# A change to a kernel

A Trainium2 kernel in Tile. Each change is traced through the code before it is run; then its result is given, and at the end why.

## The inputs

The reference program's inputs, by name, type and shape:

~~~text
L0_attn_a_x: float32 [16, 256, 128]
L0_attn_a_w_in: float32 [384, 128]
L0_attn_a_b_in: float32 [384]
L0_attn_a_w_out: float32 [128, 128]
L0_attn_a_b_out: float32 [128]
L0_attn_b_W_x: float32 [128, 96]
L0_attn_b_W_dt: float32 [64, 128]
L0_attn_b_b_dt: float32 [128]
L0_attn_b_A_log: float32 [128, 16]
L0_attn_b_D: float32 [128]
L0_attn_b_W_out: float32 [128, 128]
L0_attn_b_b_out: float32 [128]
L0_ffn_gate_w: float32 [128, 8]
L0_ffn_w1: float32 [8, 128, 512]
L0_ffn_w2: float32 [8, 512, 128]
~~~

## The kernel

This version passes the check below. Lines that stand in the diff are not repeated here, as marked.

~~~python
from contextlib import ExitStack
import concourse.bass as bass
import concourse.tile as tile
from concourse import mybir
from concourse.bass import ts
from concourse.masks import make_identity
from concourse._compat import with_exitstack
F32 = mybir.dt.float32
BF16 = mybir.dt.bfloat16
I32 = mybir.dt.int32
U32 = mybir.dt.uint32
AF = mybir.ActivationFunctionType
ALU = mybir.AluOpType
AX = mybir.AxisListType
PSUM = bass.MemoryType.PSUM
P = 128
L = 256
TB = 512
NSEQ = TB // L
NTT = TB // P
NGR = 2
SL = 256
BIG = 3.0e38
RSQRT = float(0x5F3759DF)
@with_exitstack
def tile_layers(
    ctx: ExitStack,
    tc: tile.TileContext,
    xT: bass.AP,
    wvT: bass.AP,
    bv: bass.AP,
    woT: bass.AP,
    bo: bass.AP,
    w_x: bass.AP,
    w_dt: bass.AP,
    b_dt: bass.AP,
    a_log: bass.AP,
    d_skip: bass.AP,
    w_so: bass.AP,
    b_so: bass.AP,
    gate_w: bass.AP,
    w1: bass.AP,
    w2: bass.AP,
    outT: bass.AP,
):
    nc = tc.nc
    NTOK = xT.shape[1]
    NE, _, FF = w1.shape
    NFC = FF // P
    R = w_dt.shape[0]
    NS = a_log.shape[1]
    GT = NTOK // NGR
    GB = GT // TB
# ... lines 54 to 87 stand in the diff
    bdt_s = load("bdt_s", [P, 1], b_dt, nc.scalar)
    na_s = load("na_s", [P, NS], a_log, nc.scalar)
    dsk_s = load("dsk_s", [P, 1], d_skip, nc.scalar)
    wso_s = load("wso_s", [P, P], w_so, nc.scalar)
# ... lines 92 to 106 stand in the diff
        channel_multiplier=-1,
    )
    rank = const.tile([P, GN, NE], F32, tag="rank", name="rank")
    for e in range(NE):
        nc.gpsimd.memset(rank[:, :, e : e + 1], float(NE - e))
    tcarry = filled("tcarry", [P, NE, GN], 1.0)
    nc.gpsimd.memset(tcarry[:, :, 0:1], 0.0)
    tileno = const.tile([1, NJ, NE], F32, tag="tileno", name="tileno")
    nc.gpsimd.iota(
# ... lines 116 to 153 stand in the diff
    nc.vector.tensor_copy(bow, bo_s.to_broadcast([P, P]))
    matmul(pb[:, 0:P], bvw, wo_s, True, False)
    matmul(pb[:, 0:P], bow, ident, False, True)
# ... lines 157 to 175 stand in the diff
        )
        for _ in range(3):
# ... lines 178 to 241 stand in the diff
        ohs, tops = [], []
        for i in range(2):
            top, at, oh = small(f"top{i}", 1), small(f"at{i}", 1), small(f"oh{i}")
            nc.vector.tensor_reduce(top, lg, AX.X, ALU.max)
            nc.vector.tensor_tensor(oh, lg, wide(top), ALU.is_equal)
            nc.vector.tensor_tensor(oh, oh, rank, ALU.mult)
            nc.vector.tensor_reduce(at, oh, AX.X, ALU.max)
            nc.vector.tensor_tensor(oh, rank, wide(at), ALU.is_equal)
            if i == 0:
                rest = small("rest")
                nc.vector.scalar_tensor_tensor(rest, oh, -BIG, lg, ALU.mult, ALU.add)
                lg = rest
            ohs.append(oh)
# ... lines 255 to 265 stand in the diff
            cum.rearrange("p e t -> p (e t)"), tcarry.rearrange("p e t -> p (e t)"),
            tot.rearrange("p e t -> p (e t)"), 0.0, ALU.mult, ALU.add,
        )
        ni = by_expert("ni", 1, I32)
        nc.vector.tensor_scalar(ni, cum[:, :, GN - 1 : GN], float(SL - 1), None, ALU.add)
        nc.vector.tensor_scalar(ni, ni, 8, None, ALU.arith_shift_right)
        nt, ends = by_expert("nt", 1), by_expert("ends", 1)
        nc.vector.tensor_copy(nt, ni)
        nc.vector.tensor_tensor_scan(
# ... lines 275 to 329 stand in the diff
            e = nc.sync.value_load(s["eji"][0:1, j : j + 1], min_val=0, max_val=NE - 1)
            w1t = fp.tile([P, FF], F32, tag="w1t", name=f"w1t{n}")
            nc.sync.dma_start(out=w1t, in_=w1[bass.ds(e, 1)].rearrange("o d f -> d (o f)"))
            w2t = fp.tile([P, NFC, P], F32, tag="w2t", name=f"w2t{n}")
# ... lines 334 to 542 stand in the diff
    from concourse.bass_utils import run_bass_kernel_spmd
    a = {k.removeprefix("L0_"): np.asarray(v) for k, v in inputs.items()}
    x = a["attn_a_x"]
    b, l, d = x.shape
    heads = 16
    wv = a["attn_a_w_in"].reshape(heads, 3, d // heads, d)[:, 2].reshape(d, d)
    bv = a["attn_a_b_in"].reshape(heads, 3, d // heads)[:, 2].reshape(d, 1)
    laid = {
        "xT": x.reshape(b * l, d).T,
        "wvT": wv.T,
        "bv": bv,
        "woT": a["attn_a_w_out"].T,
        "bo": a["attn_a_b_out"].reshape(d, 1),
        "w_x": a["attn_b_W_x"],
        "w_dt": a["attn_b_W_dt"],
        "b_dt": a["attn_b_b_dt"].reshape(d, 1),
        "a_log": a["attn_b_A_log"],
        "d_skip": a["attn_b_D"].reshape(d, 1),
        "w_so": a["attn_b_W_out"],
        "b_so": a["attn_b_b_out"].reshape(d, 1),
        "gate_w": a["ffn_gate_w"],
        "w1": a["ffn_w1"],
        "w2": a["ffn_w2"],
    }
    nc = bacc.Bacc("TRN2", target_bir_lowering=False, num_devices=1)
    arrays, args = {}, []
    for name, v in laid.items():
        v = np.ascontiguousarray(v)
        arrays[f"in_{name}"] = v
        args.append(
            nc.dram_tensor(f"in_{name}", v.shape, mybir.dt.from_np(v.dtype), kind="ExternalInput").ap()
        )
    args.append(nc.dram_tensor("out_T", (d, b * l), F32, kind="ExternalOutput").ap())
    with tile.TileContext(nc) as tc:
        tile_layers(tc, *args)
    r = run_bass_kernel_spmd(nc, [arrays], core_ids=[0])
    return np.ascontiguousarray(r.results[0]["out_T"].T).reshape(b, l, d)
~~~

## The check

Each version is built for the chip and then run in the instruction-level simulator with its race detector on. The run must end, and the outputs must be finite and agree with the reference within bounds. A version can fail by a data race, a semaphore race, a deadlock, NaN or inf, wrong values, a read of memory that it has not written, or a refusal by the build. The simulator fills memory that was never written with NaN and refuses most reads of bytes that still belong to an earlier tile. Tile gives a tile its slot at its first write; tiles of one tag take their slots in the order in which the code first writes them, while other ready work may be reordered; a deadlock over slots is found when the kernel is built.

## Change 1, to the kernel above

~~~diff
--- before.py
+++ after.py
@@ -54,34 +54,32 @@
     GN = GT // P
     NJ = (2 * GT + NE * (SL - 1)) // SL
     SC = SL // P
+    W = P + 1
+    NSL = NJ * SL
     const = ctx.enter_context(tc.tile_pool(name="const", bufs=1))
     res = ctx.enter_context(tc.tile_pool(name="res", bufs=2))
     wk = ctx.enter_context(tc.tile_pool(name="wk", bufs=2))
-    sm = ctx.enter_context(tc.tile_pool(name="sm", bufs=1))
+    sm = ctx.enter_context(tc.tile_pool(name="sm", bufs=2))
     fp = ctx.enter_context(tc.tile_pool(name="fp", bufs=3))
     sp = ctx.enter_context(tc.tile_pool(name="sp", bufs=2))
-    ps_h = ctx.enter_context(tc.tile_pool(name="ps_h", bufs=2, space=PSUM))
-    ps_y = ctx.enter_context(tc.tile_pool(name="ps_y", bufs=1, space=PSUM))
-    ps_t = ctx.enter_context(tc.tile_pool(name="ps_t", bufs=2, space=PSUM))
-    ps_b = ctx.enter_context(tc.tile_pool(name="ps_b", bufs=2, space=PSUM))
-    ps_s = ctx.enter_context(tc.tile_pool(name="ps_s", bufs=1, space=PSUM))
+    ps = ctx.enter_context(tc.tile_pool(name="ps", bufs=1, space=PSUM))
     def matmul(out, lhsT, rhs, start=True, stop=True):
         nc.tensor.matmul(out=out, lhsT=lhsT, rhs=rhs, start=start, stop=stop)
-    def bank(pool, tag, name, shape=(P, TB)):
-        return pool.tile(list(shape), F32, tag=tag, name=name)
+    def bank(tag, name, shape=(P, TB)):
+        return ps.tile(list(shape), F32, tag=tag, name=name)
     def load(name, shape, src, engine):
         t = const.tile(shape, F32, tag=name, name=name)
         engine.dma_start(out=t, in_=src)
         return t
+    def load_x(b):
+        t = wk.tile([P, TB], F32, tag="xT", name=f"xT_{b}", bufs=4)
+        nc.sync.dma_start(out=t, in_=xT[:, ts(b, TB)])
+        return t
     wv_s = load("wv_s", [P, P], wvT, nc.scalar)
     wo_s = load("wo_s", [P, P], woT, nc.scalar)
+    xT_s = {b: load_x(b) for b in range(4)}
     bv_s = load("bv_s", [P, 1], bv, nc.scalar)
     bo_s = load("bo_s", [P, 1], bo, nc.scalar)
-    xT_s = []
-    for b in range(NTOK // TB):
-        t = wk.tile([P, TB], F32, tag="xT", name=f"xT_{b}", bufs=3)
-        nc.sync.dma_start(out=t, in_=xT[:, ts(b, TB)])
-        xT_s.append(t)
     gw_s = load("gw_s", [P, NE], gate_w, nc.scalar)
     wx_s = load("wx_s", [P, R + 2 * NS], w_x, nc.scalar)
     wdt_s = load("wdt_s", [R, P], w_dt, nc.scalar)
@@ -92,15 +90,17 @@
     bso_s = load("bso_s", [P, 1], b_so, nc.scalar)
     ident = const.tile([P, P], F32, tag="ident", name="ident")
     make_identity(nc, ident)
-    def filled(name, shape, value, dtype=F32, engine=None):
+    def filled(name, shape, value, dtype=F32):
         t = const.tile(shape, dtype, tag=name, name=name)
-        (engine or nc.gpsimd).memset(t, value)
+        nc.gpsimd.memset(t, value)
         return t
-    one_c = filled("one_c", [P, 1], 1.0)
-    lneps = filled("lneps", [P, 1], 13.815510557964274)
-    ones_l = filled("ones_l", [P, L], 1.0)
+    ones_d = filled("ones_d", [P, P], 1.0 / P)
+    blank = filled("blank", [P, SC, W], 0.0)
+    nc.gpsimd.iota(
+        blank[:, :, P : P + 1].bitcast(U32), pattern=[[1, SC], [0, 1]], base=2 * GT,
+        channel_multiplier=SC,
+    )
     onesb = filled("onesb", [P, P], 1.0, BF16)
-    ones_d = filled("ones_d", [P, P], 1.0 / P)
     before = const.tile([P, P], BF16, tag="before", name="before")
     nc.gpsimd.affine_select(
         out=before, in_=onesb, pattern=[[1, P]], compare_op=ALU.is_gt, fill=0.0, base=0,
@@ -116,38 +116,42 @@
         tileno, pattern=[[1, NJ], [0, NE]], base=0, channel_multiplier=0,
         allow_small_or_imprecise_dtypes=True,
     )
-    sel = const.tile([96, 2 * NS, P], BF16, tag="sel", name="sel")
-    for q in range(3):
-        nc.vector.tensor_copy(
-            sel[32 * q : 32 * q + 32],
-            ident[:32, :32].unsqueeze(2).to_broadcast([32, 2 * NS, P]),
+    goal = const.tile([P, 2, GN], U32, tag="goal", name="goal")
+    nc.gpsimd.iota(goal, pattern=[[1, 2], [2 * P, GN]], base=0, channel_multiplier=2)
+    one_c = filled("one_c", [P, 1], 1.0)
+    lneps = filled("lneps", [P, 1], 13.815510557964274)
+    ones_l = filled("ones_l", [P, L], 1.0)
+    decay = []
+    for i in range(2):
+        t = const.tile([P, 2, NSEQ, L], F32, tag=f"decay{i}", name=f"decay{i}")
+        nc.gpsimd.memset(t[:, :, :, 0:1], 0.0)
+        decay.append(t)
+    slots = [
+        [tc.dram_tile([NSL, W], F32, name=f"slots{k}_{g}") for k in range(2)] for g in range(NGR)
+    ]
+    ys = [tc.dram_tile([2 * GT + SL, P], F32, name=f"ys_{g}") for g in range(NGR)]
+    def clear(g, k):
+        nc.sync.dma_start(
+            out=slots[g][k - 1].rearrange("(j p c) w -> p j (c w)", p=P, c=SC),
+            in_=blank.rearrange("p c w -> p (c w)").unsqueeze(1).to_broadcast([P, NJ, SC * W]),
         )
-    ZW = NJ * SC * P // 16
-    zero = filled("zero", [P, ZW], 0.0)
-    slots, yslots = [], []
-    for g in range(NGR):
-        s = tc.dram_tile([NJ * SL, P], F32, name=f"slots_{g}")
-        view = s.rearrange("(p r) d -> p (r d)", p=P)
-        for k in range(16):
-            nc.gpsimd.dma_start(out=view[:, ts(k, ZW)], in_=zero)
-        slots.append(s)
-        yslots.append(tc.dram_tile([NJ * SL, P], F32, name=f"yslots_{g}"))
-    pt = bank(ps_t, "t", "wvt_p")
+    clear(0, 1)
+    pt = bank("t", "wvt_p")
     nc.tensor.transpose(pt[:, 0:P], wv_s, ident)
     wv_t = wk.tile([P, P], F32, tag="wtmp", name="wv_t")
     nc.vector.tensor_copy(wv_t, pt[:, 0:P])
-    pw = bank(ps_t, "t", "watt_p")
+    pw = bank("h", "watt_p")
     matmul(pw[:, 0:P], wv_t, wo_s)
     wvo = wk.tile([P, P], F32, tag="wtmp", name="wvo")
     nc.vector.tensor_copy(wvo, pw[:, 0:P])
     centre = wk.tile([P, P], F32, tag="wtmp", name="centre")
-    nc.vector.tensor_tensor(centre, ident, ones_d, ALU.subtract)
-    pw = bank(ps_t, "t", "wcen_p")
+    nc.gpsimd.tensor_tensor(centre, ident, ones_d, ALU.subtract)
+    pw = bank("t", "wcen_p")
     matmul(pw[:, 0:P], centre, wvo)
     iw = const.tile([P, 2, P], F32, tag="iw", name="iw")
-    nc.vector.tensor_copy(iw[:, 0, :], ident)
+    nc.gpsimd.tensor_copy(iw[:, 0, :], ident)
     nc.vector.tensor_copy(iw[:, 1, :], pw[:, 0:P])
-    pb = bank(ps_t, "t", "batt_p")
+    pb = bank("h", "batt_p")
     bvw = wk.tile([P, P], F32, tag="wtmp", name="bvw")
     nc.vector.tensor_copy(bvw, bv_s.to_broadcast([P, P]))
     bow = wk.tile([P, P], F32, tag="wtmp", name="bow")
@@ -157,19 +161,20 @@
     batt = const.tile([P, P], F32, tag="batt", name="batt")
     nc.vector.tensor_copy(batt, pb[:, 0:P])
     st = [dict() for _ in range(NGR)]
-    def rows(g, tag, bufs=None):
-        return res.tile([P, GN, P], F32, tag=tag, name=f"{tag}_{g}", bufs=bufs)
+    for g in range(NGR):
+        st[g]["x"] = res.tile([P, GN, P], F32, tag="x", name=f"x_{g}")
+        st[g]["stats"] = res.tile([P, GN, 6], F32, tag="stats", name=f"stats_{g}")
+    def rows(tag, name):
+        return res.tile([P, GN, P], F32, tag=tag, name=name, bufs=3)
     def rstd_of(stats, n, name):
-        def small(tag, dtype=F32):
-            return sm.tile([P, n], dtype, tag=f"{tag}{n}", name=f"{tag}_{name}", bufs=2)
-        mean, d, m2, v = small("mean"), small("dif"), small("m2"), small("var")
-        nc.vector.tensor_tensor(mean, stats[:, :, 1], stats[:, :, 4], ALU.add)
-        nc.vector.tensor_scalar(mean, mean, 0.5, None, ALU.mult)
+        def small(tag):
+            return sm.tile([P, n], F32, tag=f"{tag}{n}", name=f"{tag}_{name}")
+        mean, d, v = small("mean"), small("dif"), small("var")
         nc.vector.tensor_tensor(d, stats[:, :, 1], stats[:, :, 4], ALU.subtract)
-        nc.vector.tensor_tensor(m2, stats[:, :, 2], stats[:, :, 5], ALU.add)
+        nc.vector.tensor_tensor(v, stats[:, :, 2], stats[:, :, 5], ALU.add)
         nc.vector.scalar_tensor_tensor(d, d, 0.25, d, ALU.mult, ALU.mult)
-        nc.vector.tensor_scalar(m2, m2, 1.0 / P, 1e-5, ALU.mult, ALU.add)
-        nc.vector.tensor_tensor(v, m2, d, ALU.add)
+        nc.vector.tensor_scalar(v, v, 1.0 / P, 1e-5, ALU.mult, ALU.add)
+        nc.vector.tensor_tensor(v, v, d, ALU.add)
         r, t = small("rstd"), small("rt")
         nc.vector.tensor_scalar(
             r.bitcast(I32), v.bitcast(I32), -0.5, RSQRT, ALU.mult, ALU.add
@@ -178,64 +183,80 @@
             nc.vector.tensor_tensor(t, r, r, ALU.mult)
             nc.vector.scalar_tensor_tensor(t, t, -0.5, v, ALU.mult, ALU.mult)
             nc.vector.scalar_tensor_tensor(r, t, 1.5, r, ALU.add, ALU.mult)
-        return mean, r
-    def normalize(out, x, stats, lo, n, name):
+        nc.vector.tensor_tensor(mean, stats[:, :, 1], stats[:, :, 4], ALU.add)
+        nc.vector.scalar_tensor_tensor(mean, mean, -0.5, r, ALU.mult, ALU.mult)
+        return r, mean
+    def statistics(g, lo, n):
         for t in range(lo, lo + n):
-            nc.vector.bn_stats(out=stats[:, t, :], in_=x[:, t, :])
-        mean, r = rstd_of(stats[:, lo : lo + n, :], n, name)
+            nc.vector.bn_stats(out=st[g]["stats"][:, t, :], in_=st[g]["x"][:, t, :])
+    def normalize(out, g, lo, n, r, m):
         for t in range(n):
-            nc.vector.tensor_scalar(
-                out[:, lo + t, :], x[:, lo + t, :], mean[:, t : t + 1], r[:, t : t + 1],
-                ALU.subtract, ALU.mult,
+            nc.scalar.activation(
+                out[:, t, :], st[g]["x"][:, lo + t, :], AF.Identity,
+                bias=m[:, t : t + 1], scale=r[:, t : t + 1],
             )
-    def transposed(x, lo, name):
-        pt = bank(ps_t, "t", name)
+    def transposed(x, lo, tag, name):
+        pt = bank(tag, name)
         for t in range(NTT):
             nc.tensor.transpose(pt[:, ts(t, P)], x[:, lo + t, :], ident)
         return pt
-    def attention(g, b):
+    def attention(g, half):
         s = st[g]
-        if b == 0:
-            s["x"], s["xn"] = rows(g, "x"), rows(g, "xn")
-            s["stats"] = res.tile([P, GN, 6], F32, tag="stats", name=f"stats_{g}")
-        xt = xT_s[g * GB + b]
+        n = 2 * NTT
+        lo = half * n
         pas = []
-        for k in range(NTT // 2):
-            pa = bank(ps_h, "h", f"pa_{g}_{b}_{k}", [P, 2, 2, P])
-            for i in range(2):
-                matmul(pa[:, i], xt[:, ts(2 * k + i, P)], iw)
+        for i in range(2):
+            b = g * GB + 2 * half + i
+            if b + 4 < NTOK // TB and b not in xT_s:
+                xT_s[b] = load_x(b)
+            xt = xT_s.pop(b)
+            pa = bank("BC"[i], f"pa_{b}", [P, NTT, 2, P])
+            for t in range(NTT):
+                matmul(pa[:, t], xt[:, ts(t, P)], iw)
             pas.append(pa)
-        sts = sm.tile([P, NTT, 6], F32, tag="sts", name=f"sts_{g}_{b}", bufs=2)
-        for t in range(NTT):
-            nc.vector.bn_stats(out=sts[:, t, :], in_=pas[t // 2][:, t % 2, 0, :])
-        _, r = rstd_of(sts, NTT, f"a{g}_{b}")
-        lo = b * NTT
-        for t in range(NTT):
-            x = s["x"][:, lo + t, :]
+            if b + 4 < NTOK // TB:
+                xT_s[b + 4] = load_x(b + 4)
+        yield
+        sts = sm.tile([P, n, 6], F32, tag="sts", name=f"sts_{g}_{half}")
+        for t in range(n):
+            nc.vector.bn_stats(out=sts[:, t, :], in_=pas[t // NTT][:, t % NTT, 0, :])
+        r, _ = rstd_of(sts, n, f"a{g}_{half}")
+        for t in range(n):
             nc.vector.scalar_tensor_tensor(
-                x, pas[t // 2][:, t % 2, 1, :], r[:, t : t + 1], batt, ALU.mult, ALU.add
+                s["x"][:, lo + t, :], pas[t // NTT][:, t % NTT, 1, :], r[:, t : t + 1], batt,
+                ALU.mult, ALU.add,
             )
-        for k in range(NTT // 2):
-            x = s["x"][:, lo + 2 * k : lo + 2 * k + 2, :]
-            nc.vector.tensor_tensor(x, x, pas[k][:, :, 0, :], ALU.add)
-        gate(g, b, 1)
-    def gate(g, b, k):
+        for i in range(2):
+            x = s["x"][:, lo + i * NTT : lo + (i + 1) * NTT, :]
+            nc.vector.tensor_tensor(x, x, pas[i][:, :, 0, :], ALU.add)
+        yield
+        yield from gate(g, half, 1)
+    def gate(g, half, k):
         s = st[g]
-        if b == 0:
+        n = 2 * NTT
+        lo = half * n
+        if half == 0:
             s["lg"] = res.tile([P, GN, NE], F32, tag="lg", name=f"lg{k}_{g}")
-        lo = b * NTT
-        normalize(s["xn"], s["x"], s["stats"], lo, NTT, f"f{k}_{g}_{b}")
-        pt = transposed(s["xn"], lo, f"xnT{k}_{g}_{b}")
-        xnT = wk.tile([P, TB], F32, tag="xnT", name=f"xnTs{k}_{g}_{b}")
-        nc.scalar.copy(xnT, pt)
-        lp = bank(ps_b, "bc", f"lp{k}_{g}_{b}", [P, NTT, NE])
-        for t in range(NTT):
-            matmul(lp[:, t, :], xnT[:, ts(t, P)], gw_s)
-        nc.scalar.copy(s["lg"][:, lo : lo + NTT, :], lp)
+            s["xn"] = rows("u", f"xn{k}_{g}")
+        statistics(g, lo, n)
+        r, m = rstd_of(s["stats"][:, lo : lo + n, :], n, f"f{k}_{g}_{half}")
+        for i in range(2):
+            at = lo + i * NTT
+            normalize(s["xn"][:, at : at + NTT, :], g, at, NTT, r[:, ts(i, NTT)], m[:, ts(i, NTT)])
+            yield
+            pt = transposed(s["xn"], at, "t", f"xnT{k}_{g}_{half}_{i}")
+            xnT = wk.tile([P, TB], F32, tag="xnT", name=f"xnTs{k}_{g}_{half}_{i}")
+            nc.scalar.copy(xnT, pt)
+            yield
+            lp = bank("t", f"lp{k}_{g}_{half}_{i}", [P, NTT, NE])
+            for t in range(NTT):
+                matmul(lp[:, t, :], xnT[:, ts(t, P)], gw_s)
+            nc.vector.tensor_copy(s["lg"][:, at : at + NTT, :], lp)
+            yield
     def route(g, k):
         s = st[g]
         def small(tag, width=NE, dtype=F32):
-            return sm.tile([P, GN, width], dtype, tag=tag, name=f"{tag}{k}_{g}", bufs=2)
+            return sm.tile([P, GN, width], dtype, tag=tag, name=f"{tag}{k}_{g}")
         def wide(t):
             return t.to_broadcast([P, GN, NE])
         lg = s["lg"]
@@ -255,11 +276,15 @@
             tops.append(top)
         both = small("both", dtype=BF16)
         nc.vector.tensor_tensor(both, ohs[0], ohs[1], ALU.add)
-        pc = bank(ps_b, "bc", f"pc{k}_{g}", [P, 2, GN, NE])
+        pc = bank("t", f"pc{k}_{g}", [P, 2, GN, NE])
         matmul(pc[:, 0], before, both)
         matmul(pc[:, 1], onesb, both)
+        yield
+        p1, p2 = small("p1", 1), small("p2", 1)
+        nc.vector.tensor_tensor(p2, tops[1], tops[0], ALU.subtract)
+        nc.scalar.activation(p2, p2, AF.Exp)
         def by_expert(tag, width=GN, dtype=F32):
-            return sm.tile([P, NE, width], dtype, tag=tag, name=f"{tag}{k}_{g}", bufs=2)
+            return sm.tile([P, NE, width], dtype, tag=tag, name=f"{tag}{k}_{g}")
         tot, cum = by_expert("tot"), by_expert("cum")
         nc.vector.tensor_copy(tot, pc[:, 1].rearrange("p t e -> p e t"))
         nc.vector.tensor_tensor_scan(
@@ -275,55 +300,66 @@
             ends.rearrange("p e o -> p (e o)"), ones_l[:, :NE],
             nt.rearrange("p e o -> p (e o)"), 0.0, ALU.mult, ALU.add,
         )
-        over = sm.tile([1, NJ, NE], F32, tag="over", name=f"over{k}_{g}", bufs=2)
-        nc.vector.tensor_tensor(
-            over, ends[0:1].rearrange("p e o -> p o e").to_broadcast([1, NJ, NE]), tileno, ALU.is_le
-        )
-        ej = sm.tile([1, NJ], F32, tag="ej", name=f"ej{k}_{g}", bufs=2)
-        nc.vector.tensor_reduce(ej, over, AX.X, ALU.add)
-        eji = sm.tile([1, NJ], I32, tag="eji", name=f"eji{k}_{g}", bufs=2)
-        nc.vector.tensor_scalar(eji, ej, float(NE - 1), None, ALU.min)
-        s["eji"] = eji
-        nc.vector.tensor_tensor(ends, ends, nt, ALU.subtract)
+        starts = by_expert("starts", 1)
+        nc.vector.tensor_tensor(starts, ends, nt, ALU.subtract)
         nc.vector.tensor_tensor(cum, cum, tot, ALU.subtract)
         off = by_expert("off")
         nc.vector.scalar_tensor_tensor(
-            off, ends.to_broadcast([P, NE, GN]), float(SL), cum, ALU.mult, ALU.add
+            off, starts.to_broadcast([P, NE, GN]), float(SL), cum, ALU.mult, ALU.add
         )
         slot = small("slot")
         nc.vector.tensor_tensor(slot, pc[:, 0], off.rearrange("p e t -> p t e"), ALU.add)
-        idx = []
+        s["idx"] = []
         for i in range(2):
             m, f, u = small("m"), small("sf", 1), small(f"idx{i}", 1, U32)
             nc.vector.tensor_tensor(m, ohs[i], slot, ALU.mult)
             nc.vector.tensor_reduce(f, m, AX.X, ALU.add)
             nc.vector.tensor_copy(u, f)
-            idx.append(u)
-        s["idx"] = idx
-        p1, p2 = small("p1", 1), small("p2", 1)
-        nc.vector.tensor_tensor(p2, tops[1], tops[0], ALU.subtract)
-        nc.scalar.activation(p2, p2, AF.Exp)
+            s["idx"].append(u)
         nc.vector.tensor_scalar(p1, p2, 1.0, None, ALU.add)
         nc.vector.reciprocal(p1, p1)
         nc.vector.tensor_tensor(p2, p2, p1, ALU.mult)
         s["p"] = (p1, p2)
-    def dispatch(g, k):
+        yield
+        over = sm.tile([1, NJ, NE], F32, tag="over", name=f"over{k}_{g}")
+        ej = sm.tile([1, NJ], F32, tag="ej", name=f"ej{k}_{g}")
+        s["eji"] = sm.tile([1, NJ], I32, tag="eji", name=f"eji{k}_{g}")
+        def tile_experts():
+            nc.vector.tensor_tensor(
+                over, ends[0:1].rearrange("p e o -> p o e").to_broadcast([1, NJ, NE]), tileno,
+                ALU.is_le,
+            )
+            nc.vector.tensor_reduce(ej, over, AX.X, ALU.add)
+            nc.vector.tensor_scalar(s["eji"], ej, float(NE - 1), None, ALU.min)
+        key = f"in{k}_{g}"
+        for b in range(GB):
+            lo = b * NTT
+            for i in range(2):
+                r = wk.tile([P, NTT, W], F32, tag="row", name=f"row{k}_{g}_{b}_{i}", bufs=4)
+                nc.vector.tensor_tensor(
+                    r[:, :, 0:P], s["xn"][:, lo : lo + NTT, :],
+                    s["p"][i][:, lo : lo + NTT, :].to_broadcast([P, NTT, P]), ALU.mult,
+                )
+                nc.vector.tensor_copy(
+                    r[:, :, P : P + 1].bitcast(U32), goal[:, i, lo : lo + NTT].unsqueeze(2)
+                )
+                for t in range(NTT):
+                    inst = nc.gpsimd.indirect_dma_start(
+                        out=slots[g][k - 1],
+                        out_offset=bass.IndirectOffsetOnAxis(ap=s["idx"][i][:, lo + t, :], axis=0),
+                        in_=r[:, t, :],
+                        in_offset=None,
+                    )
+                    tc.declare_no_dep(inst.ins, group=key, reason="a slot has one token")
+                    tc.add_to_no_dep_group(key, inst.ins)
+                    if t % 2:
+                        yield
+            if b == 0:
+                tile_experts()
+    def experts(g, k, alone):
         s = st[g]
-        key = f"scatter{k}_{g}"
-        for t in range(GN):
-            for i in range(2):
-                inst = nc.gpsimd.indirect_dma_start(
-                    out=slots[g],
-                    out_offset=bass.IndirectOffsetOnAxis(ap=s["idx"][i][:, t, :], axis=0),
-                    in_=s["xn"][:, t, :],
-                    in_offset=None,
-                )
-                tc.declare_no_dep(inst.ins, group=key, reason="a slot has one token")
-                tc.add_to_no_dep_group(key, inst.ins)
-    def experts(g, k):
-        s = st[g]
-        xin = slots[g].rearrange("(j p c) d -> j p c d", p=P, c=SC)
-        yout = yslots[g].rearrange("(j p c) d -> j p c d", p=P, c=SC)
+        xin = slots[g][k - 1].rearrange("(j p c) w -> j p c w", p=P, c=SC)
+        key = f"out{k}_{g}"
         live = {}
         def fetch(j):
             n = f"{k}_{g}_{j}"
@@ -334,209 +370,327 @@
             nc.sync.dma_start(
                 out=w2t, in_=w2[bass.ds(e, 1)].rearrange("o (c p) d -> p (o c) d", p=P)
             )
-            xs = fp.tile([P, SC, P], F32, tag="xs", name=f"xs{n}")
+            xs = fp.tile([P, SC, W], F32, tag="xs", name=f"xs{n}", bufs=5)
             nc.sync.dma_start(out=xs, in_=xin[j])
             live[j] = dict(w1=w1t, w2=w2t, xs=xs)
         def enter(j):
             v, n = live[j], f"{k}_{g}_{j}"
-            pt = bank(ps_t, "t", f"xsT{n}", [P, SL])
+            pt = bank("t", f"xsT{n}", [P, SL])
             for c in range(SC):
-                nc.tensor.transpose(pt[:, ts(c, P)], v["xs"][:, c, :], ident)
-            v["xsT"] = fp.tile([P, SL], F32, tag="xsT", name=f"xsTs{n}")
-            nc.vector.tensor_copy(v["xsT"], pt)
-        def up(j):
+                nc.tensor.transpose(pt[:, ts(c, P)], v["xs"][:, c, 0:P], ident)
+            v["xsT"] = fp.tile([P, SL], F32, tag="xsT", name=f"xsTs{n}", bufs=2)
+            if alone:
+                nc.vector.tensor_copy(v["xsT"], pt)
+            else:
+                nc.scalar.copy(v["xsT"], pt)
+        def up(j, half):
             v, n = live[j], f"{k}_{g}_{j}"
-            v["h"] = []
-            for half in range(NFC // 2):
-                ph = bank(ps_h, "h", f"ph{n}_{half}", [P, 2, SL])
-                for i in range(2):
-                    matmul(ph[:, i], v["w1"][:, ts(2 * half + i, P)], v["xsT"])
-                h = fp.tile([P, 2, SL], F32, tag="h", name=f"h{n}_{half}", bufs=4)
+            if half == 0:
+                v["h"] = fp.tile([P, NFC, SL], F32, tag="h", name=f"h{n}", bufs=2)
+            if not alone:
+                ph = bank("h", f"ph{n}_{half}", [P, 2, SL])
+            elif half == 0:
+                v["ph"] = bank("BC"[j % 2], f"ph{n}", [P, NFC, SL])
+                ph = v["ph"][:, 0:2]
+            else:
+                ph = v["ph"][:, 2:4]
+            for i in range(2):
+                matmul(ph[:, i], v["w1"][:, ts(2 * half + i, P)], v["xsT"])
+            h = v["h"][:, 2 * half : 2 * half + 2]
+            if alone and half:
+                nc.vector.tensor_scalar(h, ph, 0.0, None, ALU.max)
+            else:
                 nc.scalar.activation(h, ph, AF.Relu)
-                v["h"].append(h)
-        def down(j):
+        def down(j, half):
             v, n = live[j], f"{k}_{g}_{j}"
-            py = bank(ps_y, "y", f"py{n}", [P, SL])
-            for c in range(NFC):
-                matmul(py, v["w2"][:, c, :], v["h"][c // 2][:, c % 2], c == 0, c == NFC - 1)
-            v["yT"] = fp.tile([P, SL], F32, tag="yT", name=f"yT{n}")
-            nc.scalar.copy(v["yT"], py)
+            if half == 0:
+                v["py"] = bank("y", f"py{n}", [P, SL])
+            for c in (2 * half, 2 * half + 1):
+                matmul(v["py"], v["w2"][:, c, :], v["h"][:, c], c == 0, c == NFC - 1)
+            if half:
+                v["yT"] = fp.tile([P, SL], F32, tag="yT", name=f"yT{n}", bufs=2)
+                nc.scalar.copy(v["yT"], v["py"])
         def leave(j):
             v, n = live.pop(j), f"{k}_{g}_{j}"
-            pt = bank(ps_t, "t", f"yr{n}", [P, SC, P])
+            pt = bank("t" if not alone else "h", f"yr{n}", [P, SC, P])
             for c in range(SC):
                 nc.tensor.transpose(pt[:, c], v["yT"][:, ts(c, P)], ident)
             yr = fp.tile([P, SC, P], F32, tag="yr", name=f"yrs{n}")
-            nc.vector.tensor_copy(yr, pt)
-            nc.sync.dma_start(out=yout[j], in_=yr)
+            if alone:
+                nc.vector.tensor_copy(yr, pt)
+            else:
+                nc.scalar.copy(yr, pt)
+            for c in range(SC):
+                inst = nc.gpsimd.indirect_dma_start(
+                    out=ys[g],
+                    out_offset=bass.IndirectOffsetOnAxis(
+                        ap=v["xs"][:, c, P : P + 1].bitcast(U32), axis=0
+                    ),
+                    in_=yr[:, c, :],
+                    in_offset=None,
+                )
+                tc.declare_no_dep(inst.ins, group=key, reason="a row has one slot, or no reader")
+                tc.add_to_no_dep_group(key, inst.ins)
         fetch(0)
         fetch(1)
         enter(0)
-        for j in range(NJ + 1):
+        up(0, 0)
+        yield
+        up(0, 1)
+        yield
+        for j in range(NJ):
             if j + 2 < NJ:
                 fetch(j + 2)
             if j + 1 < NJ:
                 enter(j + 1)
-            if j < NJ:
-                up(j)
+            yield
             if j >= 1:
                 leave(j - 1)
-            if j < NJ:
-                down(j)
-    def combine(g, k, b):
-        s = st[g]
-        for t in range(b * NTT, b * NTT + NTT):
-            x = s["x"][:, t, :]
-            for i in range(2):
-                y = wk.tile([P, P], F32, tag="yg", name=f"yg{k}_{g}_{t}_{i}", bufs=8)
-                nc.gpsimd.indirect_dma_start(
-                    out=y,
-                    out_offset=None,
-                    in_=yslots[g],
-                    in_offset=bass.IndirectOffsetOnAxis(ap=s["idx"][i][:, t, :], axis=0),
-                )
-                nc.vector.scalar_tensor_tensor(
-                    x, y, s["p"][i][:, t, :], x, ALU.mult, ALU.add
-                )
+            yield
+            if j + 1 < NJ:
+                up(j + 1, 0)
+            yield
+            down(j, 0)
+            yield
+            if j + 1 < NJ:
+                up(j + 1, 1)
+            yield
+            down(j, 1)
+            yield
+        leave(NJ - 1)
+        yield
+    def collect(g, k, b):
+        y = wk.tile([P, NTT, 2, P], F32, tag="yy", name=f"yy{k}_{g}_{b}")
+        nc.sync.dma_start(
+            out=y.rearrange("p t i d -> p t (i d)"),
+            in_=ys[g][0 : 2 * GT].rearrange("(t p i) d -> p t (i d)", p=P, i=2)[
+                :, b * NTT : (b + 1) * NTT
+            ],
+        )
+        x = st[g]["x"][:, b * NTT : (b + 1) * NTT, :]
+        nc.vector.tensor_tensor(x, x, y[:, :, 0, :], ALU.add)
+        nc.vector.tensor_tensor(x, x, y[:, :, 1, :], ALU.add)
+    sel = const.tile([96, 2 * NS, P], BF16, tag="sel", name="sel")
+    def mixer_weights():
+        for q in range(3):
+            nc.gpsimd.tensor_copy(
+                sel[32 * q : 32 * q + 32],
+                ident[:32, :32].unsqueeze(2).to_broadcast([32, 2 * NS, P]),
+            )
+        nc.scalar.activation(na_s, na_s, AF.Exp)
+        nc.vector.tensor_scalar(ha_s, na_s, -0.5, None, ALU.mult)
+        nc.vector.tensor_scalar(na_s, na_s, -1.0, None, ALU.mult)
+        pt = bank("t", "wxr_p")
+        nc.tensor.transpose(pt[0:R, 0:P], wx_s[:, 0:R], ident)
+        wxr = wk.tile([R, P], F32, tag="wtmp", name="wxr")
+        nc.vector.tensor_copy(wxr, pt[0:R, 0:P])
+        pw = bank("t", "wd_p")
+        matmul(pw[:, 0:P], wxr, wdt_s)
+        nc.vector.tensor_copy(wd_s, pw[:, 0:P])
+        nc.vector.tensor_scalar(wsd_s, wso_s, dsk_s, None, ALU.mult)
+        nc.vector.tensor_scalar(wso_s, wso_s, 0.5, None, ALU.mult)
     ha_s = const.tile([P, NS], F32, tag="ha_s", name="ha_s")
-    nc.scalar.activation(na_s, na_s, AF.Exp)
-    nc.vector.tensor_scalar(ha_s, na_s, -0.5, None, ALU.mult)
-    nc.vector.tensor_scalar(na_s, na_s, -1.0, None, ALU.mult)
-    pt = bank(ps_t, "t", "wxr_p")
-    nc.tensor.transpose(pt[0:R, 0:P], wx_s[:, 0:R], ident)
-    wxr = wk.tile([R, P], F32, tag="wtmp", name="wxr")
-    nc.vector.tensor_copy(wxr, pt[0:R, 0:P])
-    pw = bank(ps_t, "t", "wd_p")
-    matmul(pw[:, 0:P], wxr, wdt_s)
     wd_s = const.tile([P, P], F32, tag="wd_s", name="wd_s")
-    nc.vector.tensor_copy(wd_s, pw[:, 0:P])
     wsd_s = const.tile([P, P], F32, tag="wsd_s", name="wsd_s")
-    nc.vector.tensor_scalar(wsd_s, wso_s, dsk_s, None, ALU.mult)
-    nc.vector.tensor_scalar(wso_s, wso_s, 0.5, None, ALU.mult)
-    decay = []
-    for i in range(3):
-        t = const.tile([P, NSEQ, L], F32, tag=f"decay{i}", name=f"decay{i}")
-        nc.gpsimd.memset(t[:, :, 0:1], 0.0)
-        decay.append(t)
     def before_ssm(g):
         s = st[g]
-        def wide(tag, bufs=1):
-            return sp.tile([P, GB, TB], F32, tag=tag, name=f"{tag}_{g}", bufs=bufs)
-        s["u"], s["delta"], s["pieces"] = wide("u", 2), wide("delta", 2), []
-        z = wide("z")
-        lt = s["xn"].rearrange("p (b t) d -> p b (t d)", b=GB)
         for b in range(GB):
-            lo = b * NTT
-            normalize(s["xn"], s["x"], s["stats"], lo, NTT, f"s_{g}_{b}")
-            pt = transposed(s["xn"], lo, f"uT_{g}_{b}")
-            u = s["u"][:, b, :]
-            nc.scalar.copy(u, pt)
-            dp = bank(ps_t, "t", f"dp_{g}_{b}")
-            matmul(dp, wd_s, u)
-            nc.scalar.activation(s["delta"][:, b, :], dp, AF.Relu, bias=bdt_s)
-            nc.scalar.activation(z[:, b, :], dp, AF.Abs, bias=bdt_s)
-            bc = bank(ps_b, "bc", f"bcr_{g}_{b}", [2 * NS, TB])
-            matmul(bc, wx_s[:, R : R + 2 * NS], u)
-            pcs = sp.tile([96, TB], BF16, tag="pieces", name=f"pieces_{g}_{b}", bufs=GB + 2)
-            r1 = sp.tile([2 * NS, TB], F32, tag="r1", name=f"r1_{g}_{b}", bufs=1)
-            p2 = sp.tile([2 * NS, TB], BF16, tag="p2", name=f"p2_{g}_{b}", bufs=1)
-            nc.scalar.copy(pcs[0:32], bc)
-            nc.vector.tensor_tensor(r1, bc, pcs[0:32], ALU.subtract)
-            nc.scalar.copy(p2, r1)
-            nc.vector.tensor_tensor(pcs[64:96], r1, p2, ALU.subtract)
-            nc.scalar.copy(pcs[32:64], p2)
-            s["pieces"].append(pcs)
-        nc.scalar.activation(z, z, AF.Exp, scale=-1.0)
-        nc.scalar.activation(lt, z, AF.Ln, bias=one_c)
-        d = s["delta"]
-        nc.gpsimd.tensor_tensor(d, d, lt, ALU.add)
-        nc.vector.tensor_scalar(lt, z, 1.0, -1.0, ALU.add, ALU.add)
-        nc.gpsimd.tensor_tensor(z, z, lt, ALU.subtract)
-        nc.gpsimd.tensor_tensor(d, d, z, ALU.add)
-    def ssm(g, b):
+            collect(g, 1, b)
+            statistics(g, b * NTT, NTT)
+            yield
+        r, m = rstd_of(s["stats"], GN, f"s_{g}")
+        u_all = rows("u", f"u_{g}")
+        s["u"] = u_all.rearrange("p (b t) d -> p b (t d)", b=GB)
+        s["delta"] = sp.tile([P, GB, TB], F32, tag="delta", name=f"delta_{g}")
+        s["pieces"] = []
+        yield
+        for b2 in range(GB // 2):
+            z = sp.tile([P, 2, TB], F32, tag="z", name=f"z_{g}_{b2}", bufs=1)
+            lt = sp.tile([P, 2, TB], F32, tag="lt", name=f"lt_{g}_{b2}", bufs=1)
+            for i in range(2):
+                b = 2 * b2 + i
+                lo = b * NTT
+                xn = wk.tile([P, NTT, P], F32, tag="xnT", name=f"xns_{g}_{b}")
+                normalize(xn, g, lo, NTT, r[:, lo : lo + NTT], m[:, lo : lo + NTT])
+                yield
+                pt = transposed(xn, 0, "t", f"uT_{g}_{b}")
+                u = s["u"][:, b, :]
+                nc.scalar.copy(u, pt)
+                yield
+                dp = bank("t", f"dp_{g}_{b}")
+                matmul(dp, wd_s, u)
+                nc.scalar.activation(s["delta"][:, b, :], dp, AF.Relu, bias=bdt_s)
+                nc.scalar.activation(z[:, i, :], dp, AF.Abs, bias=bdt_s)
+                yield
+                bc = bank("t", f"bcr_{g}_{b}", [2 * NS, TB])
+                matmul(bc, wx_s[:, R : R + 2 * NS], u)
+                pcs = sp.tile([96, TB], BF16, tag="pieces", name=f"pieces_{g}_{b}", bufs=GB + 2)
+                r1 = sp.tile([2 * NS, TB], F32, tag="r1", name=f"r1_{g}_{b}", bufs=1)
+                p2 = sp.tile([2 * NS, TB], BF16, tag="p2", name=f"p2_{g}_{b}", bufs=1)
+                nc.scalar.copy(pcs[0:32], bc)
+                nc.vector.tensor_tensor(r1, bc, pcs[0:32], ALU.subtract)
+                nc.scalar.copy(p2, r1)
+                nc.vector.tensor_tensor(pcs[64:96], r1, p2, ALU.subtract)
+                nc.scalar.copy(pcs[32:64], p2)
+                s["pieces"].append(pcs)
+                yield
+            nc.scalar.activation(z, z, AF.Exp, scale=-1.0)
+            nc.scalar.activation(lt, z, AF.Ln, bias=one_c)
+            d = s["delta"][:, 2 * b2 : 2 * b2 + 2, :]
+            nc.gpsimd.tensor_tensor(d, d, lt, ALU.add)
+            nc.vector.tensor_scalar(lt, z, 1.0, -1.0, ALU.add, ALU.add)
+            nc.gpsimd.tensor_tensor(z, z, lt, ALU.subtract)
+            nc.gpsimd.tensor_tensor(d, d, z, ALU.add)
+            yield
+    def ssm(g):
         s = st[g]
-        u, delta, pcs = s["u"][:, b, :], s["delta"][:, b, :], s["pieces"][b]
-        later = sp.tile([P, NSEQ, L + 1], F32, tag="later", name=f"later_{g}_{b}")
-        nc.gpsimd.memset(later[:, :, L : L + 1], 0.0)
-        for q in range(NSEQ):
+        pairs = [(b, n) for b in range(GB) for n in range(0, NS, 2)]
+        blocks, live = {}, {}
+        def begin(b):
+            delta, u = s["delta"][:, b, :], s["u"][:, b, :]
+            later = sp.tile([P, NSEQ, L + 1], F32, tag="later", name=f"later_{g}_{b}")
+            nc.gpsimd.memset(later[:, :, L : L + 1], 0.0)
+            for q in range(NSEQ):
+                nc.vector.tensor_tensor_scan(
+                    later[:, q, 0:L][:, ::-1], ones_l, delta[:, ts(q, L)][:, ::-1], 0.0,
+                    ALU.mult, ALU.add,
+                )
+            du = sp.tile([P, TB], F32, tag="du", name=f"du_{g}_{b}")
+            nc.gpsimd.tensor_tensor(du, delta, u, ALU.mult)
+            blocks[b] = dict(later=later, du=du, delta=delta.rearrange("p (s l) -> p s l", l=L))
+        def curves(i):
+            b, n = pairs[i]
+            v = blocks[b]
+            a = decay[i % 2]
+            th = sp.tile([P, 2, TB], F32, tag="th", name=f"th_{g}_{b}_{n}", bufs=3)
+            for k in range(2):
+                nc.scalar.activation(
+                    a[:, k, :, 1:L], v["delta"][:, :, 1:L], AF.Exp, scale=na_s[:, n + k : n + k + 1]
+                )
+                nc.scalar.activation(
+                    th[:, k, :].rearrange("p (s l) -> p s l", l=L), v["later"][:, :, 1 : L + 1],
+                    AF.Tanh, bias=lneps, scale=ha_s[:, n + k : n + k + 1],
+                )
+            live[i] = dict(a=a, th=th)
+        def spread(i, tag, off):
+            b, n = pairs[i]
+            p = bank(tag, f"{tag}_{g}_{b}_{n}", [P, 2, TB])
+            for k in range(2):
+                matmul(p[:, k, :], sel[:, off + n + k, :], s["pieces"][b])
+            live[i][tag] = p
+        def weigh(i):
+            b, n = pairs[i]
+            v = live[i]
+            v["w"] = sp.tile([P, 2, TB], F32, tag="w", name=f"w_{g}_{b}_{n}")
+            du = blocks[b]["du"].unsqueeze(1).to_broadcast([P, 2, TB])
+            nc.vector.tensor_tensor(v["w"], du, v["B"], ALU.mult)
+        def scan(i):
+            v = live[i]
+            w = v["w"].rearrange("p k t -> p (k t)")
             nc.vector.tensor_tensor_scan(
-                later[:, q, 0:L][:, ::-1], ones_l, delta[:, ts(q, L)][:, ::-1], 0.0,
-                ALU.mult, ALU.add,
+                w, v["a"].rearrange("p k s l -> p (k s l)"), w, 0.0, ALU.mult, ALU.add
             )
-        du = sp.tile([P, TB], F32, tag="du", name=f"du_{g}_{b}")
-        nc.gpsimd.tensor_tensor(du, delta, u, ALU.mult)
-        so = bank(ps_s, "so", f"so_{g}_{b}")
-        matmul(so, wsd_s, u, True, False)
-        dv = delta.rearrange("p (s l) -> p s l", l=L)
-        def tmp(tag, bufs=3):
-            return sp.tile([P, TB], F32, tag=tag, name=f"{tag}_{g}_{b}_{n}", bufs=bufs)
-        for n in range(NS):
-            a = decay[n % 3]
+        def read(i):
+            v = live[i]
+            nc.vector.scalar_tensor_tensor(v["th"], v["th"], 1.0, v["C"], ALU.add, ALU.mult)
+            nc.gpsimd.tensor_tensor(v["th"], v["th"], v["w"], ALU.mult)
+        def add(i):
+            b, n = pairs[i]
+            v = live.pop(i)
+            if n == 0:
+                blocks[b]["so"] = bank("s", f"so_{g}_{b}")
+                matmul(blocks[b]["so"], wsd_s, s["u"][:, b, :], True, False)
+            for k in range(2):
+                matmul(blocks[b]["so"], wso_s, v["th"][:, k, :], False, n + k == NS - 1)
+        def end(b):
+            so = blocks.pop(b)["so"]
+            sos = sp.tile([P, NTT, P], F32, tag="sos", name=f"sos_{g}_{b}")
             nc.scalar.activation(
-                a[:, :, 1:L], dv[:, :, 1:L], AF.Exp, scale=na_s[:, n : n + 1]
+                sos.rearrange("p t d -> p (t d)"), so, AF.Identity, bias=bso_s
             )
-            th = tmp("th")
-            nc.scalar.activation(
-                th.rearrange("p (s l) -> p s l", l=L), later[:, :, 1 : L + 1], AF.Tanh,
-                bias=lneps, scale=ha_s[:, n : n + 1],
-            )
-            bp = bank(ps_b, "bc", f"bp_{g}_{b}_{n}")
-            matmul(bp, sel[:, n, :], pcs)
-            w = tmp("w")
-            nc.vector.tensor_tensor(w, du, bp, ALU.mult)
-            h = tmp("hs")
-            nc.vector.tensor_tensor_scan(
-                h, a.rearrange("p s l -> p (s l)"), w, 0.0, ALU.mult, ALU.add
-            )
-            cp = bank(ps_b, "bc", f"cp_{g}_{b}_{n}")
-            matmul(cp, sel[:, NS + n, :], pcs)
-            nc.vector.scalar_tensor_tensor(th, th, 1.0, cp, ALU.add, ALU.mult)
-            q = tmp("q")
-            nc.gpsimd.tensor_tensor(q, h, th, ALU.mult)
-            matmul(so, wso_s, q, False, n == NS - 1)
-        sos = sp.tile([P, NTT, P], F32, tag="sos", name=f"sos_{g}_{b}")
-        nc.scalar.activation(
-            sos.rearrange("p t d -> p (t d)"), so, AF.Identity, bias=bso_s
+            yield
+            pt = transposed(sos, 0, "t", f"soT_{g}_{b}")
+            x = s["x"][:, b * NTT : b * NTT + NTT, :]
+            nc.vector.tensor_tensor(x, x, pt.rearrange("p (t d) -> p t d", d=P), ALU.add)
+            yield
+            if b % 2:
+                yield from gate(g, b // 2, 2)
+        tails = []
+        N = len(pairs)
+        begin(0)
+        curves(0)
+        spread(0, "B", 0)
+        spread(0, "C", NS)
+        weigh(0)
+        for i in range(N):
+            b, n = pairs[i]
+            if n == NS - 4 and b + 1 < GB:
+                begin(b + 1)
+            if i + 1 < N:
+                curves(i + 1)
+                spread(i + 1, "B", 0)
+            yield
+            scan(i)
+            if tails:
+                next(tails[0], None)
+            if i >= 1:
+                add(i - 1)
+                if pairs[i - 1][1] == NS - 2:
+                    tails = [end(pairs[i - 1][0])]
+            yield
+            read(i)
+            if i + 1 < N:
+                spread(i + 1, "C", NS)
+            yield
+            if i + 1 < N:
+                weigh(i + 1)
+            if tails:
+                next(tails[0], None)
+            yield
+        for t in tails:
+            yield from t
+        add(N - 1)
+        yield from end(GB - 1)
+    def finish(g):
+        for b in range(GB):
+            collect(g, 2, b)
+            pt = transposed(st[g]["x"], b * NTT, "th"[b % 2], f"oT_{g}_{b}")
+            o = wk.tile([P, TB], F32, tag="xnT", name=f"oTs_{g}_{b}")
+            nc.scalar.copy(o, pt)
+            nc.sync.dma_start(out=outT[:, ts(g * GB + b, TB)], in_=o)
+            yield
+    def together(main, side=None, rate=1.0):
+        due = 0.0
+        for _ in main:
+            due += rate
+            while side is not None and due >= 1.0:
+                next(side, None)
+                due -= 1.0
+    def chain(*gens):
+        for gen in gens:
+            yield from gen
+    def do(f, *a):
+        f(*a)
+        yield
+    E = mybir.EngineType
+    with tc.manual_schedule(engines={E.PE, E.DVE, E.Activation, E.SP}):
+        together(chain(attention(0, 0), attention(0, 1)))
+        together(route(0, 1), chain(do(clear, 1, 1), attention(1, 0), attention(1, 1)), 1.0)
+        together(
+            experts(0, 1, True),
+            chain(route(1, 1), do(mixer_weights), do(clear, 0, 2), do(clear, 1, 2)), 0.5,
         )
-        pt = transposed(sos, 0, f"soT_{g}_{b}")
-        x = s["x"][:, b * NTT : b * NTT + NTT, :]
-        nc.vector.tensor_tensor(x, x, pt.rearrange("p (t d) -> p t d", d=P), ALU.add)
-    def finish(g, b):
-        pt = transposed(st[g]["x"], b * NTT, f"oT_{g}_{b}")
-        o = wk.tile([P, TB], F32, tag="oT", name=f"oTs_{g}_{b}")
-        nc.scalar.copy(o, pt)
-        nc.sync.dma_start(out=outT[:, ts(g * GB + b, TB)], in_=o)
-    for g in range(NGR):
-        for b in range(GB):
-            attention(g, b)
-        route(g, 1)
-        dispatch(g, 1)
-    experts(0, 1)
-    for b in range(GB):
-        combine(0, 1, b)
-    before_ssm(0)
-    for b in range(GB):
-        ssm(0, b)
-        gate(0, b, 2)
-    route(0, 2)
-    dispatch(0, 2)
-    experts(1, 1)
-    for b in range(GB):
-        combine(1, 1, b)
-    before_ssm(1)
-    for b in range(GB):
-        ssm(1, b)
-        gate(1, b, 2)
-    experts(0, 2)
-    for b in range(GB):
-        combine(0, 2, b)
-        finish(0, b)
-    route(1, 2)
-    dispatch(1, 2)
-    experts(1, 2)
-    for b in range(GB):
-        combine(1, 2, b)
-        finish(1, b)
+        e1 = experts(1, 1, False)
+        together(before_ssm(0), e1, 1.0)
+        together(ssm(0), e1, 1.0)
+        together(e1)
+        together(before_ssm(1), route(0, 2), 1.0)
+        e2 = experts(0, 2, False)
+        together(ssm(1), e2, 1.1)
+        together(e2)
+        together(route(1, 2), finish(0), 0.3)
+        together(experts(1, 2, True))
+        together(finish(1))
 def kernel(**inputs):
     import numpy as np
     import concourse.bacc as bacc
~~~

### Trace

1. The diff in order.
- Pools: five PSUM pools become one, `ps`, `bufs=1`, with tags t, h, B, C, y, s. `sm` goes to `bufs=2`. `load_x` has four xT slots.
- Constants: `blank` (zeros, with a row number in column P), `goal`, and two `decay` tiles.
- DRAM: `slots[g][k]` with W=129 columns, `ys` of 2·GT+SL rows, and `clear`.
- Weights set-up: banks t and h alternate, and some copies move to GpSimd.
- `rows`, `rstd_of`, `normalize`: bias and scale now go through ScalarE.
- `attention`, `gate`, `route`, `experts`, `before_ssm`, `ssm`, `finish` become generators with `yield`; `collect` replaces `combine`.
- The driver: `together` interleaves a main and a side generator inside `tc.manual_schedule(engines={E.PE, E.DVE, E.Activation, E.SP})`.

2. PSUM space. t, h, y and s hold at most 512 fp32, one bank each. B and C hold `[P, NTT, 2, P]` = 4·2·128 = 1024 fp32, or `[P, 2, TB]` = 1024, or `[P, NFC, SL]` = 4·256 = 1024, two banks each. The total is 1+1+2+2+1+1 = 8 banks. The Trainium skill's PSUM page gives 8 banks per partition, so it fits exactly. Each matmul in `pa[:, t]` writes 256 columns, inside one bank, and `p[:, k, :]` writes 512, exactly one. Each accumulating group (`py` in y, `so` in s, `batt_p` in h) has a bank to itself while it is open, so no other start flag clears its bits.

3. Sizes. `attention` has two halves of two blocks with `b = g * GB + 2 * half + i`, so covering a group takes GB=4; then GT=2048, GN=16 and NTOK=4096. `ph[:, 2:4]` with NFC halves gives NFC=4. `load_x` starts with blocks 0 to 3; block 0's matmuls precede the load of block 4, which takes its slot. That order closes.

4. Are the scattered rows complete? `goal` is i + 2P·t + 2p, that is 2·token+i, covering 0 to 4095 = 2·GT−1. `blank` gives unused slots 2·GT + SC·p + c, at most 2·GT+255, inside the 2·GT+SL rows. Every row that `collect` reads (`0 : 2 * GT`) has a writer, and `clear` writes every slot before the scatter. `xs` carries the row number to the output scatter, so the index is written before its read.

5. Now `bufs=1` with interleaving. A tile of tag t gives up its slot only after all its accessors. Does any generator yield between writing a t bank and reading it?
- `gate`: `pt` is copied before the `yield`, and `lp` likewise.
- `before_ssm`: `uT`, `dp` and `bcr` each have their readers before the `yield`.
- `ssm.end`: the same for `soT`. `enter`, `leave` (when not alone) and `mixer_weights` also finish within a step.
- `route`: `pc = bank("t", ...)`, two matmuls, then `yield`. The readers `nc.vector.tensor_copy(tot, pc[:, 1]...)` and `nc.vector.tensor_tensor(slot, pc[:, 0], ...)` come after that `yield`.
So `pc` is the one live t bank across a step. Each use of `route` has to be run.

6. `together(route(0, 1), chain(do(clear, 1, 1), ...), 1.0)`. Main yields with `pc` live and due becomes 1.0, so the side runs one step: `clear(1, 1)`, a DMA only. Main then reads `pc`. Closed. Route yields 2 + 4·4 = 18 times; the side needs 1 + 2·8 = 17 yields, so `attention(1, ...)` finishes and `st[1]["lg"]` is complete.

7. `together(experts(0, 1, True), chain(route(1, 1), ...), 0.5)`.
- Main's first step: `fetch(0)`, `fetch(1)`, `enter(0)`, `up(0, 0)`, yield. due = 0.5, no side step.
- Second: `up(0, 1)`, yield. due = 1.0, so the side runs: `route(1, 1)` goes to its first `yield`, leaving `pc1_1` written in t and unread. due = 0.
- Third, j=0: `fetch(2)`, then `enter(1)`, since NJ = (4096 + NE·255)//256 is at least 16. `enter(1)` makes `bank("t", "xsT0_0_1")` and transposes into it. yield, due = 0.5.
- Fourth: no `leave` at j=0, yield, due = 1.0. Only now does the side emit the reads of `pc1_1`.
So a new t tile is first written while `pc1_1` still has readers to come.

8. Can those readers run ahead? The new tile's transposes on PE wait for `pc1_1` to be released, which needs `tot` and `slot`, both on VectorE. With `alone` true, `enter(1)` has `nc.vector.tensor_copy(v["xsT"], pt)`, on VectorE too, emitted before them. `manual_schedule` names `E.DVE` and `E.PE`, so those engines keep the written order; the Trainium skill's PSUM page also calls the VectorE queue strict FIFO. The cycle: transpose of `xsT0_0_1` waits for the slot of `pc1_1`; that slot waits for the VectorE read of `pc1_1`; that read stands behind the VectorE copy of `xsT0_0_1`; that copy waits for the transpose. No second buffer exists, as `ps` has `bufs=1` and `bank` passes no override. In a free schedule the later VectorE reads could have been picked first; the manual order takes that away.

9. The other uses. `together(before_ssm(1), route(0, 2), 1.0)`: between the two route steps main does `collect` and `statistics`, with no t bank, so it closes. `together(route(1, 2), finish(0), 0.3)`: due is 0.3 after the first yield, no side step, closed. Only step 7's pairing is caught.

10. Remaining places, briefly. w1t with three slots: `fetch(j+2)` reuses the slot of j−1, whose `up` is already emitted; w2t's `down(j-1, 1)` likewise. Tag h with one buffer: `ph` and `yr` have their readers in the same step. `B` and `C` in `experts(0, 1, True)` alternate by j, and each `ph` is read within its steps before j+2 needs it. These orders close. GpSimd's new operands (`tensor_copy`, `tensor_tensor` on `ident`, `iw`, `sel`) are all in SBUF.

11. Weighing. Nothing found before the driver fails. The cycle in step 8 does not depend on timing: all four edges come from the emitted order and the single t slot. It rests on `manual_schedule` holding the written order on VectorE, as its argument states. The forecast is a deadlock over the t slot, found at build.

Verdict before the run: it deadlocks (chance of passing: 9 in 100).

### Result

The version deadlocked.

~~~text
DeadlockException: Deadlock detected!
Tile later_0_2_3210 (needed by I-3211, InstMemset from kernel.py::552) is waiting for a slot of tag 'later' of pool 'sp' (bufs=2); all of that tag's slots are held by later_0_0_2493, later_0_1_2808.
Tile w2t1_0_3_1017 (needed by I-1018, InstDMACopy from kernel.py::370) is waiting for a slot of tag 'w2t' of pool 'fp' (bufs=3); all of that tag's slots are held by w2t1_0_0_861, w2t1_0_1_876, w2t1_0_2_927.
Tile xsT1_0_1_931 (needed by I-932, InstMatmult from kernel.py::380) is waiting for a slot of tag 't' of pool 'ps' (bufs=1); all of that tag's slots are held by pc1_1_913.
If the tiles on a line above must be live at the same time, raise bufs= for their tag or give some of them another tag.
  line 730, in kernel: with tile.TileContext(nc) as tc:
~~~

## Trying a fix

Steps 7 and 8 found it: `xsT1_0_1_931` waits for the only `t` slot, held by `pc1_1_913`; the `w2t` and `later` lines follow from that stall. A repair needs a bank that no generator paired with `route` uses; tag `s` is one and keeps every `yield`.

~~~diff
--- before.py
+++ after.py
@@ -277,5 +277,5 @@
         both = small("both", dtype=BF16)
         nc.vector.tensor_tensor(both, ohs[0], ohs[1], ALU.add)
-        pc = bank("t", f"pc{k}_{g}", [P, 2, GN, NE])
+        pc = bank("s", f"pc{k}_{g}", [P, 2, GN, NE])
         matmul(pc[:, 0], before, both)
         matmul(pc[:, 1], onesb, both)
~~~

`enter(1)` then waits only for `t` tiles whose readers are already emitted. Tag `s` otherwise serves `so`, and no `route` runs beside `ssm`; each `so` is read before the next `route` starts. With NE likely 8, `pc` needs 256 fp32, so the total stays at 8 banks. Step counts are unchanged. The remaining risk is a later slot cycle or race that this deadlock hid, but the other tags close on recount. Chance of passing: 86 in 100.

The patched version failed with a data race.

~~~text
RaceCondition: Single-core race (core 0)
WRITE(ys_0_154) without proper synchronization with prior op WRITE(ys_0_154) that updates DMASW0_49 to 176, but this WRITE only waited on DMASW0_49 >= 160. Both are SDMA packets (numbered per (queue, engine) ring, over the whole run, in the order their producers registered them): prior is packet #80 on SWDGE queue 0 (qPoolDynamic) engine 13; current is packet #84 on SWDGE queue 0 (qPoolDynamic) engine 13: same ring (engine 13), but no packet from #80 up to (not including) #84 carries DMB or WB, and a bit on the later packet itself orders nothing before it. Remedy: DMB or WB on the earlier pack [cut]
[cut]
~~~

### A second try, on top of the first

The first fault is gone: the build closes, and a race that the deadlock hid shows. The message, cut at the end, names two writes of `ys_0` on one ring, packets 80 and 84; the later waited for 160 where the earlier raises `DMASW0_49` to 176. `clear` broadcasts one `blank` over all NJ tiles, so unused slots of every tile carry the same rows, 2·GT + SC·p + c. Scatters of different `j` thus write the same spare rows, and `declare_no_dep` in `leave` removes their order; having no reader does not make a row single-written. With no DMB or WB between them, the ring does not order a write after an earlier write. Order or distinct rows would repair this; a full blank per tile costs much SBUF, so the declaration goes. Input scatters use distinct slots and keep theirs.

~~~diff
--- before.py
+++ after.py
@@ -360,5 +360,4 @@
         s = st[g]
         xin = slots[g][k - 1].rearrange("(j p c) w -> j p c w", p=P, c=SC)
-        key = f"out{k}_{g}"
         live = {}
         def fetch(j):
@@ -422,5 +421,5 @@
                 nc.scalar.copy(yr, pt)
             for c in range(SC):
-                inst = nc.gpsimd.indirect_dma_start(
+                nc.gpsimd.indirect_dma_start(
                     out=ys[g],
                     out_offset=bass.IndirectOffsetOnAxis(
@@ -430,6 +429,4 @@
                     in_offset=None,
                 )
-                tc.declare_no_dep(inst.ins, group=key, reason="a row has one slot, or no reader")
-                tc.add_to_no_dep_group(key, inst.ins)
         fetch(0)
         fetch(1)
~~~

Each scatter into `ys` now waits for the completion of the one before, so repeated spare rows are written in order, and `collect` follows the last. Within one scatter the rows are distinct. The added waits point only to earlier work, and here every slot is taken only after its holder's accesses are emitted, so they add no cycle, and no space is used. The output scatters lose their overlap. A further race in later phases could still be hidden. Chance of passing: 85 in 100.

The patched version passed the check.

The run confirms the two patches together; neither was shown passing alone, and the patched version was not run on a chip. Removing the declaration cures the write race but adds more order than needed. Scatters whose rows do not overlap now wait too, so the change's overlap of output scatters is given up. No row that `collect` reads has two writers within one `experts` call, so this race could not change the output; the added order serves the check. Distinct spare rows would not need a full blank per tile: only the row numbers in column P must differ from tile to tile, with more spare rows in `ys`. The first try's "A repair needs a bank" was too strict as well: moving the `yield` in `route` behind the reads of `pc` would also break that cycle. The first try's 256 fp32 for `pc` rests on a guess of NE.

## Why change 1 failed

Two rules decide the case. A tile takes a slot only after the holder's accesses, so a holder's access must not stand, on an ordered engine, behind work that waits for the taker; here that work is the VectorE copy of the taker. This comes from the message and the emitted order. The first kernel kept `pc` in `ps_b` with `bufs=2`, and its `route` had no yields.

The second rule is that a no-dependency declaration over a group of scatters is sound for the check only if their rows are disjoint or something else orders the scatters that share a row. Whether a row is read later does not matter to it: two unordered writes of one row are a race. This comes from the race message and from `blank`, whose row numbers repeat for every `j`. The first kernel wrote `yout[j]`, a different region for each `j`, and declared independence only for scatters into slots that hold one token each. The scatters into `slots` in the change still meet that condition.

On a chip. The build stops while the instructions are being ordered, so no program exists and nothing reaches a chip.

The trace in hindsight. The forecast was right. Step 7 decided it by running the 0.5 rate by hand to the step where `enter(1)` meets the unread `pc1_1`; step 8 closed the cycle.

Steps 7 and 8 misname the tile as `xsT0_0_1`. With `n = f"{k}_{g}_{j}"`, k=1, g=0 and j=1 it is `xsT1_0_1`.

These counts hold on recount: 8 banks, 18 yields of `route`, 17 of its side chain, NJ at least 16. Step 8's claim that `manual_schedule` keeps the written order rested on its argument alone; the deadlock agrees with it. GB=4 in step 3 was inferred from coverage.

Step 4 asked whether each row that is read has a writer, and worked out the spare rows, but did not ask whether two scatters share one. That was the second fault, which the deadlock hid and the trace missed. The patched version passes with the output scatters ordered.

To carry over. When PSUM pools are merged into single-slot tags and generators are interleaved under a fixed engine order, list each tile still unread at a `yield`, then run the driver's rate by hand to see whether the other generator takes the same tag before those reads are emitted, with work that waits for the new tile ahead of them on an ordered engine. Where scatters are declared independent, check that their rows are disjoint, the unread spare rows included, or that another wait orders those that share a row.
